# A change to a kernel

A Trainium2 kernel in raw Bass for eight cores. Each change is traced through the code before it is run; then its result is given, and at the end why.

## The inputs

From the reference program:

~~~python
kernel_name = 'mk_xattn_ffn_d2_seqx_r4_f62a4c'
~~~

The reference program's inputs, by name, type and shape, before any split over the cores:

~~~text
x: float32 [8, 256, 256]
ctx_1024: float32 [8, 256, 256]
mask_BxSxS2_bf0: bool [8, 256, 256]
L0_xattn_Wq: float32 [256, 256]
L0_xattn_bq: float32 [256]
L0_xattn_Wk: float32 [256, 256]
L0_xattn_bk: float32 [256]
L0_xattn_Wv: float32 [256, 256]
L0_xattn_bv: float32 [256]
L0_xattn_Wo: float32 [256, 256]
L0_xattn_bo: float32 [256]
L0_xattn_rel_k_table: float32 [33, 16]
L0_xattn_rel_v_table: float32 [33, 16]
L0_ffn_W_router: float32 [256, 4]
L0_ffn_W1: float32 [4, 256, 1024]
L0_ffn_b1: float32 [4, 1024]
L0_ffn_Wo: float32 [1024, 256]
L0_ffn_bo: float32 [256]
L0_ffn_ln_gamma: float32 [256]
L0_ffn_ln_beta: float32 [256]
L1_xattn_Wq: float32 [256, 256]
L1_xattn_Wk: float32 [256, 256]
L1_xattn_Wv: float32 [256, 256]
L1_xattn_Wout: float32 [256, 256]
L1_xattn_b_out: float32 [256]
L1_ffn_weight: float32 [256, 256]
~~~

## The kernel

This version passes the check below. Parts that the changes do not touch are left out, as marked.

~~~python
from contextlib import ExitStack
import numpy as np
import concourse.bass as bass
from concourse import mybir
F32 = mybir.dt.float32
BF16 = mybir.dt.bfloat16
U8 = mybir.dt.uint8
ALU = mybir.AluOpType
ACT = mybir.ActivationFunctionType
AX = mybir.AxisListType
NCORES = 8
P = 128
S, D = 256, 256
H = 16
DK = D // H
H8 = H // 2
T = S // P
C = D // P
E, I = 4, 1024
IC = I // P
R = 16
PARTS = 3
MASKED = 1.0e30
LN_EPS = 1e-5
FFN_EPS = 1e-12
BIT_EPS = 1e-8
ROUND = 1.5 * 2.0 ** 23
ROWS = 32
RG = P // ROWS
G = H // RG
STEPS = ROWS - DK
BAND = 2 * R - 1
JB = 3 * R
WIN = ROWS + JB - 1
MARGIN = R - 1
KPAD = MARGIN + S + 2 * R + 1
SCR = P * (WIN + 1)
PASSES = 4
PAIRS = H // 2
N_PAIRS = PASSES * PAIRS
S_RING, W_RING, WT_RING = 3, 3, 6
TILE = (1, 0)
KEYS = (S, S, S, P)
WARM_UP = 12
SETUP_PACKS = {
# ... lines 46 to 48 left out
KEY_PACK = dict(wk0=C * D)
KEY_PAD = C * G * P
CONTEXT_PACKS = {
# ... lines 52 to 55 left out
LATE_PACK = dict(wo0=C * D, wr=C * E, wq1=C * D, wo1=C * D, wb=C * D)
LATE_FIRST = C * D + C * E
BLOCKS = S // R
CONSTS = dict(ident=P, mask_q=BLOCKS, step_k=BLOCKS + 1, step_v=T * STEPS, tail_mask=JB - BAND, parity=2, firsts=E)
def offsets(pack, at=0):
    out = {}
    for name, n in pack.items():
        out[name] = (at, n)
        at += n
    return out, at
def heads_of(n):
    layer, hp = n // (2 * PAIRS), n % PAIRS
    if layer == 0:
        g = 2 * (hp // RG)
        return (RG * g + hp % RG, RG * (g + 1) + hp % RG)
    return (2 * hp, 2 * hp + 1)
def wt_slot(n):
    return n + n // RG
ON_SCALAR = (0, 3, 4, 9, 10, 12, 15, 16, 17, 18, 21, 22, 23, 24, 25, 28, 29, 30, 31)
SLOTS_ON_SCALAR = {wt_slot(n) for n in ON_SCALAR}
def copies(slot):
    by_scalar = sum(i in SLOTS_ON_SCALAR for i in range(slot + 1))
    return slot + 1 - by_scalar, by_scalar
ORDER_TABLE = """
    keys1 0
    scores 0, values0 0
    scores 1
    scores 2
    scores 3, probs_T 0
    scores 4, probs_T 1
    scores 5
    scores 6
    scores 7, probs_T 2, probs_T 3
    scores 8, sums 0
    scores 9, values1 0
    scores 10, inverse 0, sums 1, probs_T 4
    scores 11, probs_T 5
    scores 12, weigh 0, unload 0, probs_T 6, probs_T 7
    scores 13, inverse 1, probs_T 8, weigh 1, probs_T 9, band_T 0, unload 1, b1 0
    scores 14
    scores 15, sums 2, rel_v 0, probs_T 10, probs_T 11, out0 0, ffn_stats 0, weigh 2, inverse 2
    probs_T 12, ffn_in 0, sums 3, unload 2, probs_T 13, router 0, probs_T 14, probs_T 15, experts 0
    weigh 3, inverse 3, unload 3, up 0, up 1, band_T 1, up 2, gelu 0, rel_v 1
    up 3, out0 1, up 4, ffn_stats 1, up 5, ffn_in 1, up 6, router 1, up 7
    experts 1, gelu 1, down 0, down 1, up 8, up 9, up 10, gelu 2, ffn_out 0
    l1_stats 0, l1_in 0, up 11, up 12, down 2, up 13, gelu 3, l1_q 0, up 14
    up 15
    scores 16
    scores 17
    scores 18
    scores 19, down 3, ffn_out 1, probs_T 16, probs_T 17
    scores 20, l1_stats 1, probs_T 18, probs_T 19
# ... lines 108 to 121 left out
ORDER = [(step, int(n)) for step, n in (entry.split() for entry in ORDER_TABLE.replace("\n", ",").split(",") if entry.strip())]
NORM_KIND = {"ffn_stats": 1, "ffn_out": 2, "l1_stats": 3, "x3_stats": 4}
NORM_ORDER = [0, 1] + [T * NORM_KIND[step] + t for step, t in ORDER if step in NORM_KIND]
def norm_count(n):
    return NORM_ORDER.index(n) + 1
def _program(nc, x, mask, consts, packs, late, rows_in, b1, w1_in, wf_in, out):
    with ExitStack() as stack:
        def sb(name, shape, dt=F32):
            return stack.enter_context(nc.sbuf_tensor(name, shape, dt))
        def sem(name):
            return stack.enter_context(nc.semaphore(name))
        def dram(name, shape):
            return nc.dram_tensor(name, shape, F32, kind="Internal").ap()
        const_mem = sb("const_mem", [P, sum(CONSTS.values())])
        const_at, _ = offsets(CONSTS)
        def const(name):
            at, n = const_at[name]
            return const_mem[:, at:at + n]
# ... lines 140 to 154 left out
        wk0_mem = w1_mem[:, (E - 1) * C * I + C * I - KEY_PAD:]
        def setup(name):
            return setup_at[name]
        def chunks(ap, c=C):
            return ap.rearrange("p (c d) -> p c d", c=c)
# ... lines 160 to 163 left out
        def late_w(name):
            at, n = late_at[name]
            return late_mem[:, at:at + n].rearrange("p (c d) -> p c d", c=C)
        wo0, wr, wq1, wo1, wb = [late_w(n) for n in LATE_PACK]
        b1_sb = sb("b1_sb", [P, E * I // P])
        b1_cut = sb("b1_cut", [P, PARTS, E * I // P], BF16)
        b1_parts = sb("b1_parts", [P, I], BF16)
        rows = sb("rows", [P, 5, D])
        BO0, BF_, GAMMA, BETA, BO1 = range(5)
        wb_bf = sb("wb_bf", [P, C, D], BF16)
        dv = sb("dv", [P, 3, P])
        mxv = sb("mxv", [P, G, P])
        start_mem = sb("start_mem", [P, 2 * C * S])
        rel0 = sb("rel0", [P, C, KPAD, H8])
        rel1 = sb("rel1", [P, C, KPAD, H8])
        w0 = sb("w0", [P, C, KPAD - MARGIN, H8])
        rel = [rel0, rel1]
        probs0, key0 = [w0, rel0], [0, MARGIN]
        probs1 = rel1[:, :, :, :].rearrange("p o k h -> p (o k h)")[:, 0:W_RING * 2 * S].rearrange("p (n i k) -> p n i k", n=W_RING, i=2)
        w0_flat = w0[:, :, :, :].rearrange("p o k h -> p (o k h)")
        rel1_flat = rel1[:, :, :, :].rearrange("p o k h -> p (o k h)")
        late_at1 = W_RING * 2 * S
        x_expert = [m.rearrange("p (e c s) -> p e c s", e=E, c=C) for m in (w0_flat[:, 0:E * C * P], rel1_flat[:, late_at1:late_at1 + E * C * P])]
        late_at1 += E * C * P
        band_T = [m.rearrange("p (m q) -> p m q", m=6) for m in (start_mem[:, 0:6 * P], rel1_flat[:, late_at1:late_at1 + 6 * P])]
# ... lines 189 to 200 left out
        sm = sb("sm", [P, S_RING, 2, S])
# ... lines 202 to 204 left out
        mx = sb("mx", [P, PASSES, H])
        sums = sb("sums", [P, PASSES, H])
        inv = sb("inv", [P, H, DK])
        inv_T = sb("inv_T", [P, T, C, P])
# ... lines 209 to 212 left out
        def tokens(name):
            return sb(name, [P, T, D])
        X, XN, X1, FN, Y, X2, N2 = [tokens(n) for n in ("X", "XN", "X1", "FN", "Y", "X2", "N2")]
        XB, XG, FB, XB2, X3 = X, X1, FN, X2, Y
        o_ext = [o_ext0[:, :, :], XN[:, :, :].rearrange("p t (g q) -> p (t g) q", q=P)]
# ... lines 218 to 221 left out
        NORMS = 5 * T
# ... lines 223 to 229 left out
        PS = stack.enter_context(nc.psum_tensor("PS", [P, 8, 512], F32))
        PT, PO, SIDE_A, SIDE_B = 3, 5, 6, 7
        XT_BANK, Q_BANK, K0_BANK = (3, 7), ((4, 2), (3, 1)), (0, 4)
        K1_BANK, V1_BANK = SIDE_B, SIDE_A
        OUT = (SIDE_A, SIDE_B)
        CHAIN_A, CHAIN_B = (SIDE_A, 0), (SIDE_B, 1)
        DOWN, N2T, Q1 = ((2, 0), (SIDE_A, 0)), ((PT, 0), (SIDE_A, C * P)), ((PT + 1, 0), (SIDE_B, 0))
        def bank(n):
            return PS[:, n, :]
        def wait_copied(engine, slot):
            for signal, count in zip(wt_sbuf, copies(slot)):
                if count:
                    engine.wait_ge(signal, count)
        def copy_of(n):
            nk = KEYS[n // PAIRS] // P
            return wt[:, n % WT_RING, 0:nk, :, :], bank(PT + wt_slot(n) % 2).rearrange("p (i k q) -> p k i q", i=2, k=T)[:, 0:nk, :, :]
        def part(at, n):
            return PS[:, at[0], at[1]:at[1] + n]
        e_scr = [dram(f"e_scr{t}", (SCR * H,)) for t in range(T)]
        w_scr = [dram(f"w_scr{t}", (SCR * H,)) for t in range(T)]
        def skewed(scr, first=0, last=JB):
            return bass.AP(scr.tensor, first * H8, [[(WIN + 1) * H8, P], [SCR * H8, C], [1, (last - first) * H8]])
        def window(scr, g, first=0, halves=C):
            return bass.AP(scr.tensor, (first * SCR + ROWS * g * WIN + ROWS * g) * H8, [[WIN * H8, ROWS], [SCR * H8, halves], [1, WIN * H8]])
# ... lines 254 to 269 left out
        zeros_made, pool_consts, steps_ready, tables_cut, pool_order, dve_order = sem("zeros_made"), sem("pool_consts"), sem("steps_ready"), sem("tables_cut"), sem("pool_order"), sem("dve_order")
        xn_ready, xT_psum, xT_sbuf = sem("xn_ready"), sem("xT_psum"), sem("xT_sbuf")
        q1_sbuf = sem("q1_sbuf")
        q_psum, q_sbuf, qr_psum, band_copied, tail_made = sem("q_psum"), sem("q_sbuf"), sem("qr_psum"), sem("band_copied"), sem("tail_made")
        step_bk_made, bd_ready, mx_ready, qx_psum, q0_ready = sem("step_bk_made"), sem("bd_ready"), sem("mx_ready"), sem("qx_psum"), sem("q0_ready")
        k0_ready = [sem(f"k0_ready{half}") for half in range(2)]
        k0_psum, v0_psum, v0_ready = sem("k0_psum"), sem("v0_psum"), sem("v0_ready")
        k1_psum, k1_ready, v1_psum, v1_ready = sem("k1_psum"), sem("k1_ready"), sem("v1_psum"), sem("v1_ready")
        wscale_ready = sem("wscale_ready")
        abs_made, wb_ready, xb_ready, mask_ready = sem("abs_made"), sem("wb_ready"), sem("xb_ready"), sem("mask_ready")
        scores_psum, scored, exped, wt_psum, weighed = [sem(n) for n in ("scores_psum", "scored", "exped", "wt_psum", "weighed")]
        wt_sbuf = [sem("wt_sbuf_by_vector"), sem("wt_sbuf_by_scalar")]
        inv_ready, unloaded = sem("inv_ready"), sem("unloaded")
        tail_masked, bandT_psum, bandT_sbuf, rel_psum, oT_ready, y_psum, x1_ready = [
            sem(n) for n in ("tail_masked", "bandT_psum", "bandT_sbuf", "rel_psum", "oT_ready", "y_psum", "x1_ready")]
        fn_ready, fb_ready, xg_ready, fnT_psum, fnT_sbuf, logits, onehot, oh_psum, ohT_sbuf, x_expert_ready = [
            sem(n) for n in ("fn_ready", "fb_ready", "xg_ready", "fnT_psum", "fnT_sbuf", "logits", "onehot", "oh_psum", "ohT_sbuf", "x_expert_ready")]
        h_psum, gelu_done, ffn_psum, x2_ready, n2_ready, xb2_ready, n2T_psum, n2T_sbuf, q1_psum, q1_ready = [
            sem(n) for n in ("h_psum", "gelu_done", "ffn_psum", "x2_ready", "n2_ready", "xb2_ready", "n2T_psum", "n2T_sbuf", "q1_psum", "q1_ready")]
        y1_psum, x3_ready, am_ready, y_scaled, aq_ready, aT_psum, aT_sbuf, bit_psum, out_ready = [
            sem(n) for n in ("y1_psum", "x3_ready", "am_ready", "y_scaled", "aq_ready", "aT_psum", "aT_sbuf", "bit_psum", "out_ready")]
        block = stack.enter_context(nc.Block())
        def of_tile(u):
            return slice(TILE[u] * P, (TILE[u] + 1) * P)
        def tile(ap, u):
            return ap[of_tile(u), :]
        @block.sync
        def _(sp):
            def load_pack(n):
                sp.dma_start(pack_at[n], packs[n]).then_inc(pack_loaded[n], 16)
# ... lines 300 to 303 left out
            def zero_scratch(u):
                sp.dma_start(skewed(e_scr[u], JB, WIN + 1), v1[:, 0, :, :].rearrange("p h d -> p (h d)")).then_inc(scr_zeroed[u], 16)
# ... lines 306 to 308 left out
            for n in ("w", "v", "r"):
                load_pack(n)
            sp.dma_start(b1_sb[:, :], b1.rearrange("e (c i) -> (e c) i", i=E * I // P)).then_inc(b1_loaded, 16)
            def windows(u, origin):
                for g in range(RG):
                    k = TILE[u] * P + ROWS * g - origin
                    yield g, slice(ROWS * g, ROWS * (g + 1)), slice(k, k + WIN)
# ... lines 316 to 323 left out
            for step, u in ORDER:
                if step == "unload" and u < 2 * T and u % 2 == 1:
                    t = u // 2
                    sp.wait_ge(exped, PAIRS * (t + 1))
                    for g, queries, keys in windows(t, MARGIN - key0[t]):
                        sp.dma_start(window(w_scr[t], g), probs0[t][queries, :, keys, :].rearrange("p o k h -> p o (k h)")).then_inc(w_written[t], 16)
                    sp.wait_ge(w_written[t], 16 * RG)
                    sp.dma_start(band[:, t, :, :, :].rearrange("p o j h -> p o (j h)"), skewed(w_scr[t])).then_inc(band_loaded[t], 16)
                elif step == "keys1":
                    sp.wait_ge(k1_ready, 1)
                    sp.wait_ge(k1_zeroed, 1)
                    for r in range(RG):
                        own = slice(ROWS * r, ROWS * (r + 1))
                        sp.dma_start(k1[own, r, :, :], k1_plain[own, :, :]).then_inc(k1_spread, 16)
                elif step == "b1":
                    sp.wait_ge(b1_zeroed, 1)
# ... lines 340 to 347 left out
        def _(pool):
            Gp = nc.gpsimd
            def deviation(n):
                pool.wait_ge(var_ready, norm_count(n))
                Gp.tensor_tensor(rs[:, n:n + 1], rs[:, n:n + 1], minus_half[:, :], ALU.pow).then_inc(rs_ready, 1)
            Gp.memset(ones[:, :], 1.0).then_inc(ones_made, 1)
            Gp.memset(minus_half[:, :], -0.5).then_inc(ones_made, 1)
            Gp.memset(wk0_mem, 0.0).then_inc(wk0_zeroed, 1)
            Gp.memset(k0[:, 2:RG, :, :], 0.0).then_inc(k0_zeroed[1], 1)
            Gp.memset(w0[:, :, S:, :], 0.0).then_inc(w0_zeroed, 1)
            pool.wait_ge(ones_made, 2)
            for u in range(T):
# ... lines 360 to 362 left out
            pool.wait_ge(wk0_zeroed, 1)
            Gp.tensor_copy(wk0_mem.rearrange("p (n d) -> p n d", d=ROWS)[:, :, 0:DK], wk0_plain[:, :, :].rearrange("p c (h d) -> p (c h) d", d=DK)).then_inc(wk0_padded, 1)
            pool.wait_ge(const_loaded, 16)
            Gp.tensor_copy(step_mem[:, :].rearrange("p (m i) -> p m i", i=R), step_blocks.unsqueeze(2).broadcast_to([P, BLOCKS + 1, R])).then_inc(steps_spread, 1)
            Gp.memset(rel0[:, :, :, :], 0.0).then_inc(zeros_made, 1)
            Gp.memset(rel1[:, :, :, :], 0.0).then_inc(zeros_made, 1)
            Gp.memset(k1[:, :, :, :], 0.0).then_inc(k1_zeroed, 1)
            def load_expert(e, half):
                at = slice(half * I // 2, (half + 1) * I // 2)
                pool.dma_start(w1[:, e, :, at], w1_in[e][:, at].rearrange("(c p) i -> p c i", p=P)).then_inc(w1_loaded[half], 16)
            pool.wait_ge(pack_loaded["r"], 16)
            dv_cut = setup("dv_plus").rearrange("p (j d) -> p j d", j=3)
            Gp.tensor_tensor(dv_cut, dv_cut, setup("dv_minus").unsqueeze(1).broadcast_to([P, 3, DK]), ALU.subtract).then_inc(tables_cut, 1)
            Gp.tensor_scalar(setup("mxv_minus"), setup("mxv_minus"), setup("mxv_sign"), None, ALU.mult).then_inc(tables_cut, 1)
            pool.wait_ge(tables_cut, 2)
            Gp.tensor_tensor(setup("mxv_plus"), setup("mxv_plus"), setup("mxv_minus"), ALU.add).then_inc(tables_cut, 1)
            pool.wait_ge(tables_cut, 3)
            Gp.tensor_tensor(dv[:, :, :].rearrange("p j (h d) -> p j h d", h=H8), dv_cut.unsqueeze(2).broadcast_to([P, 3, H8, DK]),
                             setup("of_head_v").unsqueeze(1).unsqueeze(3).broadcast_to([P, 3, H8, DK]), ALU.mult).then_inc(pool_consts, 1)
            Gp.tensor_tensor(mxv[:, :, :].rearrange("p g (h d) -> p g h d", h=H8), setup("mxv_plus").rearrange("p (g d) -> p g d", g=G).unsqueeze(2).broadcast_to([P, G, H8, DK]),
                             setup("of_head_x").rearrange("p (g h) -> p g h", g=G).unsqueeze(3).broadcast_to([P, G, H8, DK]), ALU.mult).then_inc(pool_consts, 1)
            pool.wait_ge(rel_loaded[0], 16 * RG)
            for e in range(E - 1):
                load_expert(e, 0)
            pool.wait_ge(k0_ready[0], RG)
            pool.wait_ge(k0_ready[1], 2 * RG)
            pool.wait_ge(q0_ready, 2)
            pool.wait_ge(pool_consts, 2)
            load_expert(E - 1, 0)
            pool.dma_start(late_mem[:, 0:LATE_FIRST], late[:, 0:LATE_FIRST]).then_inc(late_loaded[0], 16)
            pool.dma_start(rows[:, 0, :], rows_in[0:D].partition_broadcast(P)).then_inc(rows_loaded[0], 16)
            Gp.tensor_copy(v0[:, :, :, DK:ROWS], step_v.unsqueeze(2).broadcast_to([P, T, H, STEPS])).then_inc(steps_ready, 1)
            Gp.tensor_copy(ident_bf[:, :], ident).then_inc(steps_ready, 1)
            Gp.memset(b1_parts[:, :], 0.0).then_inc(b1_zeroed, 1)
            Gp.memset(oh[:, :], 0.0).then_inc(oh_zeroed, 1)
            pool.wait_ge(b1_loaded, 16)
            for i in range(PARTS):
                Gp.tensor_copy(b1_cut[:, i, :], b1_sb[:, :]).then_inc(b1_split, 1)
                if i + 1 < PARTS:
                    pool.wait_ge(b1_split, 2 * i + 1)
                    Gp.tensor_tensor(b1_sb[:, :], b1_sb[:, :], b1_cut[:, i, :], ALU.subtract).then_inc(b1_split, 1)
                    pool.wait_ge(b1_split, 2 * i + 2)
            pool.wait_ge(mask_loaded, 16 * T)
            Gp.tensor_scalar(mask_add[:, :, :], mask_u8[:, :, :], MASKED, None, ALU.mult).then_inc(pool_order, 1)
            pool.wait_ge(pool_order, 1)
            for u in range(T):
# ... lines 409 to 411 left out
            pool.wait_ge(xn_ready, T)
            Gp.tensor_tensor(XB[:, :, :], X[:, :, :], rows[:, BO0:BO0 + 1, :].broadcast_to([P, T, D]), ALU.add).then_inc(xb_ready, 1)
            pool.wait_ge(band_loaded[0], 16)
            for e in range(E):
                load_expert(e, 1)
            pool.dma_start(rows[:, 1:, :].rearrange("p r d -> p (r d)"), rows_in[D:].partition_broadcast(P)).then_inc(rows_loaded[1], 16)
            def add_row(dst, src, row, t):
                return Gp.tensor_tensor(dst[:, t, :], src[:, t, :], rows[:, row, :], ALU.add)
            for step, t in ORDER:
# ... lines 421 to 439 left out
        def _(act):
            A = nc.scalar
            def copy(dst, src):
                return A.activation(dst, src, ACT.Copy)
            act.dma_start(X[:, 1, :], tile(x, 1)).then_inc(x_loaded[1], 16)
# ... lines 445 to 448 left out
            for u in range(T):
                act.wait_ge(q_psum, C * u + 1)
                A.activation(q_plain[:, 0, of_tile(u)], bank(Q_BANK[u][0])[:, 0:P], ACT.Identity, bias=setup("bq")[:, 0:1]).then_inc(q_sbuf, 1)
            for t in range(T):
                if t == 1:
# ... lines 454 to 462 left out
            for half in range(2):
                act.wait_ge(k0_zeroed[half], 1)
            act.wait_ge(k0_psum, 2)
            for r in range(RG):
                own = slice(ROWS * r, ROWS * (r + 1))
                for g in range(2, G):
                    A.activation(k0[own, r, g, :], chunks(bank(K0_BANK[1]))[own, g - 2, :], ACT.Identity, bias=setup("bk")[own, g:g + 1]).then_inc(k0_ready[1], 1)
            for step, n in ORDER:
                if step == "scores":
                    a = n // PAIRS
                    act.wait_ge(scored, n + 1)
                    if n == 0:
                        act.wait_ge(w0_zeroed, 1)
                    if n - W_RING >= T * PAIRS:
                        act.wait_ge(wt_psum, wt_slot(n - W_RING) + 1)
                    for i, h in enumerate(heads_of(n)):
                        nk = KEYS[a]
                        dst = probs0[a][:, h // H8, key0[a]:key0[a] + S, h % H8] if a < T else probs1[:, n % W_RING, i, 0:nk]
                        ins = A.activation(dst, sm[:, n % S_RING, i, 0:nk], ACT.Exp, bias=mx[:, a, h:h + 1], scale=-1.0,
                                           accum_out=sums[:, a, h:h + 1])
                    ins.then_inc(exped, 1)
                elif step == "probs_T" and n in ON_SCALAR:
                    act.wait_ge(wt_psum, wt_slot(n) + 1)
                    if n >= WT_RING:
                        act.wait_ge(weighed, (n - WT_RING) // RG + 1)
                    copy(*copy_of(n)).then_inc(wt_sbuf[1], 1)
                elif step == "keys1":
                    act.wait_ge(k1_psum, 1)
                    copy(k1_plain[:, :, :], chunks(bank(K1_BANK))).then_inc(k1_ready, 1)
                elif step == "values1":
# ... lines 493 to 495 left out
                    for a in range(2):
                        ins = copy(v1[:, :, :, :].rearrange("p k (h a) d -> p k h a d", a=2)[:, :, :, a, a * DK:(a + 1) * DK],
                                   bank(V1_BANK).rearrange("p (k h a d) -> p k h a d", k=T, a=2, d=DK)[:, :, :, a, :])
                    ins.then_inc(v1_ready, 1)
                elif step == "band_T":
                    act.wait_ge(bandT_psum, n + 1)
                    copy(band_T[n][:, 0:4, :], bank(CHAIN_A[n]).rearrange("p (m q) -> p m q", m=4))
                    copy(band_T[n][:, 4:6, :], bank(CHAIN_B[n])[:, 0:2 * P].rearrange("p (m q) -> p m q", m=2)).then_inc(bandT_sbuf, 1)
                elif step == "ffn_in":
                    act.wait_ge(fnT_psum, n + 1)
                    copy(fn_T[n], bank(CHAIN_A[n])[:, 0:C * P].rearrange("p (c s) -> p c s", c=C)).then_inc(fnT_sbuf, 1)
                elif step == "gelu":
                    act.wait_ge(h_psum, (n + 1) * IC // 2)
                    half = n % 2
                    if n >= 2:
                        act.wait_ge(ffn_psum, n - 1)
                    A.activation(gelu_T[:, half * 4:half * 4 + 4, :], bank(SIDE_A + half).rearrange("p (i s) -> p i s", i=4), ACT.Gelu).then_inc(gelu_done, 1)
                elif step == "l1_in":
                    act.wait_ge(n2T_psum, n + 1)
                    copy(n2_T[:, :, :], part(N2T[n], C * P).rearrange("p (c s) -> p c s", c=C)).then_inc(n2T_sbuf, 1)
        @block.vector
        def _(dve):
            V = nc.vector
            done = [0]
            def after(ins):
                done[0] += 1
                ins.then_inc(dve_order, 1)
                dve.wait_ge(dve_order, done[0])
            def norm_stats(src, n):
                after(V.bn_stats(st6[:, n, :], src))
                V.memset(gate[:, n:n + 1], 0.0)
                after(V.bn_aggr(mv[:, n, :], st6[:, n, :]))
                V.tensor_scalar(rs[:, n:n + 1], mv[:, n, 1:2], FFN_EPS if n // T == NORM_KIND["ffn_out"] else LN_EPS, None, ALU.add).then_inc(var_ready, 1)
            def normed(dst, src, n):
                dve.wait_ge(rs_ready, norm_count(n))
                return V.tensor_scalar(dst, src, mv[:, n, 0:1], rs[:, n:n + 1], ALU.subtract, ALU.mult)
# ... lines 532 to 545 left out
            for u in range(T):
                dve.wait_ge(q_psum, C * u + 2)
                V.tensor_scalar(q_plain[:, 1, of_tile(u)], bank(Q_BANK[u][1])[:, 0:P], setup("bq")[:, 1:2], None, ALU.add).then_inc(q1_sbuf, 1)
            def clipped(u):
                dve.wait_ge(const_loaded, 16)
                dve.wait_ge(band_copied, u + 1)
                for o in range(C):
                    last = bank(5 + u).rearrange("p (o r h) -> p o r h", o=C, h=H8)[:, o, BAND:BAND + 1, :]
                    ins = V.tensor_tensor(band[:, u, o, BAND:JB, :], last.broadcast_to([P, JB - BAND, H8]),
                                          tail_mask.unsqueeze(2).broadcast_to([P, JB - BAND, H8]), ALU.mult)
                ins.then_inc(tail_made, 1)
            clipped(0)
            for half in range(2):
                dve.wait_ge(k0_zeroed[half], 1)
            for half in range(2):
                if half == 0:
                    dve.wait_ge(k0_psum, 1)
                    dve.wait_ge(step_bk_made, 1)
                    for r in range(RG):
                        own = slice(ROWS * r, ROWS * (r + 1))
                        V.tensor_tensor(k0[own, r, 0:2, :], chunks(bank(K0_BANK[0]))[own, :, :], step_bk[own, :, :], ALU.add).then_inc(k0_ready[0], 1)
                    clipped(1)
                dve.wait_ge(qx_psum, half + 1)
                V.tensor_tensor(q0[:, 2 * half:2 * half + 2, :].rearrange("p g (m i) -> p g m i", i=R), bank((7, 3)[half]).rearrange("p (g m i) -> p g m i", g=2, i=R),
                                mask_q.unsqueeze(1).unsqueeze(3).broadcast_to([P, 2, BLOCKS, R]), ALU.mult).then_inc(q0_ready, 1)
            def ternary_weight():
                dve.wait_ge(wscale_ready, 1)
                after(V.reciprocal(wsum[:, 1:2], wscale[:, :]))
                after(V.tensor_scalar(wb, wb, wsum[:, 1:2], ROUND, ALU.mult, ALU.add))
                after(V.tensor_scalar(wb, wb, -ROUND, 1.0, ALU.add, ALU.min))
                V.tensor_scalar(wb_bf[:, :, :], wb, -1.0, None, ALU.max).then_inc(wb_ready, 1)
            for step, n in ORDER:
                if step == "scores":
# ... lines 579 to 586 left out
                    if n >= S_RING:
                        dve.wait_ge(exped, n - S_RING + 1)
                    V.memset(gate[:, NORMS + n:NORMS + n + 1], 0.0)
                    for i, h in enumerate(heads_of(n)):
                        added = rel[u][:, h // H8, MARGIN:MARGIN + S, h % H8] if a < T else mask_add[:, u, 0:nk]
                        ins = V.tensor_tensor_reduce(out=sm[:, n % S_RING, i, 0:nk], in0=bank(n % S_RING)[:, i * S:i * S + nk], in1=added, scale=1.0,
                                                     scalar=3.0e38, op0=ALU.add, op1=ALU.min, accum_out=mx[:, a, h:h + 1])
                    ins.then_inc(scored, 1)
                elif step == "values0":
                    dve.wait_ge(v0_psum, 1)
                    V.tensor_copy(v0[:, :, :, 0:DK], bank(5).rearrange("p (k h d) -> p k h d", k=T, d=DK)).then_inc(v0_ready, 1)
                elif step == "probs_T" and n not in ON_SCALAR:
                    dve.wait_ge(wt_psum, wt_slot(n) + 1)
                    if n >= WT_RING:
                        dve.wait_ge(weighed, (n - WT_RING) // RG + 1)
                    V.tensor_copy(*copy_of(n)).then_inc(wt_sbuf[0], 1)
                elif step == "sums":
                    a, own = n // 2, slice(n % 2 * H8, (n % 2 + 1) * H8)
                    dve.wait_ge(exped, RG * (n + 1))
                    after(V.reciprocal(sums[:, a, own], sums[:, a, own]))
                    if n >= 2:
                        dve.wait_ge(wt_psum, (n - 1) * (RG + 1))
                    each = sums[:, a, own].unsqueeze(2).broadcast_to([P, H8, DK])
                    if a < T:
                        V.tensor_copy(inv[:, own, :], each).then_inc(inv_ready, 1)
                    else:
                        V.scalar_tensor_tensor(out=inv[:, own, :], in0=mx[:, a, own].unsqueeze(2).broadcast_to([P, H8, DK]), scalar=0.5 * MASKED,
                                               in1=each, op0=ALU.is_lt, op1=ALU.mult).then_inc(inv_ready, 1)
                elif step == "inverse":
                    slot = n * (RG + 1) + RG
                    dve.wait_ge(wt_psum, slot + 1)
                    V.tensor_copy(inv_T[:, n // 2 % T, n % 2, :], bank(PT + slot % 2)[:, 0:P]).then_inc(wt_sbuf[0], 1)
                elif step == "unload":
                    a, half = n // 2, n % 2
                    dve.wait_ge(weighed, n + 1)
                    if a < T:
                        own = slice(TILE[a] * P // R, (TILE[a] + 1) * P // R)
                        V.tensor_tensor(o_ext[a][:, 2 * half:2 * half + 2, :].rearrange("p g (m i) -> p g m i", i=R),
                                        bank(PO)[:, 2 * half * P:(2 * half + 2) * P].rearrange("p (g m i) -> p g m i", g=2, i=R),
                                        mask_q[:, own].unsqueeze(1).unsqueeze(3).broadcast_to([P, 2, P // R, R]), ALU.mult).then_inc(unloaded, 1)
                    else:
                        wait_copied(dve, (n + 1) * (RG + 1) - 1)
                        dve.wait_ge(y_psum, T)
                        if a > T:
                            dve.wait_ge(y1_psum, a - T)
                        V.tensor_tensor(o_T[:, half, :], bank(PO)[:, half * P:(half + 1) * P], inv_T[:, a % T, half, :], ALU.mult).then_inc(unloaded, 1)
                elif step == "band_T":
                    dve.wait_ge(band_loaded[n], 16)
                    V.tensor_tensor(band[:, n, :, BAND:JB, :], band[:, n, :, BAND:JB, :],
                                    tail_mask.unsqueeze(1).unsqueeze(3).broadcast_to([P, C, JB - BAND, H8]), ALU.mult).then_inc(tail_masked, 1)
                elif step == "rel_v":
                    dve.wait_ge(rel_psum, n + 1)
                    wait_copied(dve, 2 * (n + 1) * (RG + 1) - 1)
                    if n:
                        dve.wait_ge(y_psum, n)
                    V.tensor_tensor(o_T[:, :, :], bank(CHAIN_B[n])[:, 2 * P:4 * P].rearrange("p (o q) -> p o q", o=C), inv_T[:, n, :, :], ALU.mult).then_inc(oT_ready, 1)
                elif step == "out0":
                    dve.wait_ge(y_psum, n + 1)
                    dve.wait_ge(xb_ready, 1)
                    V.tensor_tensor(X1[:, n, :], bank(CHAIN_A[n])[:, 0:D], XB[:, n, :], ALU.add).then_inc(x1_ready, 1)
                elif step == "ffn_stats":
                    dve.wait_ge(x1_ready, n + 1)
# ... lines 649 to 663 left out
                elif step == "experts":
                    dve.wait_ge(oh_psum, n + 1)
                    V.tensor_copy(oh_T[:, n, :], bank(CHAIN_A[n])[:, 3 * P:4 * P]).then_inc(ohT_sbuf, 1)
                    dve.wait_ge(fnT_sbuf, n + 1)
                    for c in range(C):
                        V.tensor_tensor(x_expert[n][:, :, c, :], bank(CHAIN_B[n]).rearrange("p (e s) -> p e s", e=E),
                                        fn_T[n][:, c:c + 1, :].broadcast_to([P, E, P]), ALU.mult).then_inc(x_expert_ready, 1)
                elif step == "ffn_out":
                    dve.wait_ge(ffn_psum, 2 * (n + 1))
# ... lines 673 to 678 left out
                    dve.wait_ge(xg_ready, n + 1)
                    V.scalar_tensor_tensor(out=X2[:, n, :], in0=Y[:, n, :], scalar=rs[:, 4 + n:5 + n], in1=XG[:, n, :], op0=ALU.mult, op1=ALU.add).then_inc(x2_ready, 1)
                elif step == "l1_stats":
                    dve.wait_ge(x2_ready, n + 1)
# ... lines 683 to 687 left out
                elif step == "l1_q":
# ... lines 689 to 691 left out
                    if n == 0:
                        V.tensor_scalar(wscale[:, :], bank(PT + 1)[:, C * P:C * P + 1], 1.0 / (D * D), BIT_EPS, ALU.mult, ALU.add).then_inc(wscale_ready, 1)
                    ins.then_inc(q1_ready, 1)
                    if n == 0:
# ... lines 696 to 726 left out
        def _(pe):
            TE = nc.tensor
            def accumulate(dst, pairs, **kw):
                for i, (lhsT, rhs) in enumerate(pairs):
                    ins = TE.matmul(dst, lhsT, rhs, start=i == 0, stop=i == len(pairs) - 1, **kw)
                return ins
            def keep_warm(free_bank, products):
                for _ in range(products):
                    TE.matmul(bank(free_bank)[:, 0:P], ones[:, :].broadcast_to([P, P]), ones[:, :].broadcast_to([P, P]), start=True, stop=True)
# ... lines 736 to 749 left out
            def band_scores(u):
                pe.wait_ge(q_sbuf, u + 1)
                pe.wait_ge(q1_sbuf, u + 1)
                for o in range(C):
                    ins = TE.matmul(bank(5 + u)[:, o * D:(o + 1) * D], q_plain[:, o, of_tile(u)], bd, start=True, stop=True)
                ins.then_inc(qr_psum, 1)
# ... lines 756 to 758 left out
            def keys0(half):
                for gg in range(2):
                    g = 2 * half + gg
                    ins = accumulate(bank(K0_BANK[half])[:, gg * S:(gg + 1) * S], [(wk0[:, c, g * P:(g + 1) * P], ctxT[:, c, :]) for c in range(C)] + [(ident, step_k)] * half)
                ins.then_inc(k0_psum, 1)
# ... lines 764 to 772 left out
            def values(dst, w):
                for kt in range(T):
                    ins = accumulate(dst[:, kt * D:(kt + 1) * D], [(ctxT[:, c, kt * P:(kt + 1) * P], w[:, c, :]) for c in range(C)])
                return ins
            for step, n in ORDER:
                if step == "scores":
# ... lines 779 to 792 left out
                    if n >= S_RING:
                        pe.wait_ge(scored, n - S_RING + 1)
                    for i, h in enumerate(heads_of(n)):
                        if a < T:
# ... lines 797 to 817 left out
                elif step == "probs_T":
# ... lines 819 to 821 left out
                    if slot >= 2:
                        wait_copied(pe, slot - 2)
                    elif slot == 1:
                        pe.wait_ge(k0_ready[1], 2 * RG)
                    for i, h in enumerate(heads_of(n)):
                        for kt in range(KEYS[a] // P):
                            src = probs0[a][:, h // H8, key0[a] + kt * P:key0[a] + (kt + 1) * P, h % H8] if a < T else probs1[:, n % W_RING, i, kt * P:(kt + 1) * P]
                            ins = TE.transpose(bank(PT + slot % 2)[:, (i * T + kt) * P:(i * T + kt + 1) * P], src, ident)
                    ins.then_inc(wt_psum, 1)
                elif step == "weigh":
                    a, half = n // 2, n % 2
                    wait_copied(pe, wt_slot(RG * n + RG - 1))
                    if n == 0:
                        pe.wait_ge(v0_ready, 1)
                        pe.wait_ge(steps_ready, 1)
                    else:
                        pe.wait_ge(unloaded, n)
                    nk = KEYS[a] // P
                    for i in range(2):
                        for kt in range(nk):
                            for r in range(RG):
                                pair = RG * n + r
                                h = heads_of(pair)[i]
                                g = h // RG if a < T else half
                                v = (v0 if a < T else v1)[:, kt, h, :]
                                first, last = kt == 0 and (a < T or i == 0), kt == nk - 1 and (a < T or i == 1)
                                ins = TE.matmul(bank(PO)[ROWS * r:ROWS * (r + 1), g * P:(g + 1) * P], v, wt[:, pair % WT_RING, kt, i, :],
                                                start=first, stop=last, skip_group_check=True)
                    ins.then_inc(weighed, 1)
                elif step == "inverse":
                    slot, half = n * (RG + 1) + RG, n % 2
                    pe.wait_ge(inv_ready, n + 1)
                    wait_copied(pe, slot - 2)
                    TE.transpose(bank(PT + slot % 2)[:, 0:P], inv[:, half * H8:(half + 1) * H8, :].rearrange("p h d -> p (h d)"), ident).then_inc(wt_psum, 1)
                elif step == "band_T":
                    if n == 0:
                        pe.wait_ge(k1_ready, 1)
                        pe.wait_ge(v1_ready, 1)
                    pe.wait_ge(tail_masked, n + 1)
                    for m in range(6):
                        o, j = m // 3, m % 3
                        dst = bank(CHAIN_A[n])[:, m * P:(m + 1) * P] if m < 4 else bank(CHAIN_B[n])[:, (m - 4) * P:(m - 3) * P]
                        ins = TE.transpose(dst, band[:, n, o, R * j:R * (j + 1), :].rearrange("p j h -> p (j h)"), ident)
                    ins.then_inc(bandT_psum, 1)
                elif step == "rel_v":
                    pe.wait_ge(bandT_sbuf, n + 1)
                    pe.wait_ge(unloaded, 2 * (n + 1))
                    pe.wait_ge(pool_consts, 2)
                    for o in range(C):
                        ins = accumulate(bank(CHAIN_B[n])[:, (2 + o) * P:(3 + o) * P],
                                         [(mxv[:, 2 * o + gg, :], o_ext[n][:, 2 * o + gg, :]) for gg in range(2)] + [(dv[:, j, :], band_T[n][:, 3 * o + j, :]) for j in range(3)])
                    ins.then_inc(rel_psum, 1)
                elif step == "out0":
                    pe.wait_ge(oT_ready, n + 1)
                    pe.wait_ge(late_loaded[0], 16)
                    accumulate(bank(CHAIN_A[n])[:, 0:D], [(o_T[:, o, :], wo0[:, o, :]) for o in range(C)]).then_inc(y_psum, 1)
                elif step == "ffn_in":
                    pe.wait_ge(fn_ready, n + 1)
# ... lines 880 to 882 left out
                elif step == "router":
                    pe.wait_ge(fnT_sbuf, n + 1)
                    accumulate(bank(CHAIN_A[n])[:, 2 * P:2 * P + E], [(fn_T[n][:, c, :], wr[:, c, :]) for c in range(C)]).then_inc(logits, 1)
                elif step == "experts":
                    pe.wait_ge(onehot, n + 1)
                    for e in range(E):
                        TE.transpose(bank(CHAIN_B[n])[:, e * P:(e + 1) * P], oh[:, e:e + 1].broadcast_to([P, P]), ident)
                    TE.transpose(bank(CHAIN_A[n])[:, 3 * P:4 * P], oh[:, :], ident).then_inc(oh_psum, 1)
                elif step == "up":
                    t, i = n // IC, n % IC
# ... lines 893 to 903 left out
                elif step == "down":
                    pe.wait_ge(wf_loaded, 16)
                    if n == 0:
                        pe.wait_ge(scored, T * PAIRS)
                    pe.wait_ge(gelu_done, n + 1)
                    for i in range(n % 2 * IC // 2, (n % 2 + 1) * IC // 2):
                        ins = TE.matmul(part(DOWN[n // 2], D), gelu_T[:, i, :], wf[:, i, :], start=i == 0, stop=i == IC - 1)
                    ins.then_inc(ffn_psum, 1)
                elif step == "l1_in":
                    pe.wait_ge(n2_ready, n + 1)
                    if n == 0:
                        wait_copied(pe, 2 * T * (RG + 1) - 1)
                    for c in range(C):
                        ins = TE.transpose(part(N2T[n], C * P)[:, c * P:(c + 1) * P], N2[:, n, c * P:(c + 1) * P], ident)
                    ins.then_inc(n2T_psum, 1)
                elif step == "l1_q":
                    pe.wait_ge(n2T_sbuf, n + 1)
                    pe.wait_ge(gelu_done, 2 * n + 2)
                    if n == 0:
                        pe.wait_ge(abs_made, 1)
                        TE.matmul(bank(PT + 1)[:, C * P:C * P + 1], ones[:, :].broadcast_to([P, P]), wsum[:, 0:1], start=True, stop=True)
# ... lines 925 to 928 left out
                elif step == "out1":
                    pe.wait_ge(q1_ready, T)
                    for o in range(C):
                        pe.wait_ge(unloaded, 2 * (T + n) + o + 1)
                        ins = TE.matmul(bank(OUT[n])[:, 2 * P:4 * P], o_T[:, o, :], wo1[:, o, :], start=o == 0, stop=o == C - 1)
                    ins.then_inc(y1_psum, 1)
                elif step == "bit":
# ... lines 936 to 941 left out
                    pe.wait_ge(wb_ready, 1)
                    accumulate(bank(OUT[n])[:, 2 * P:4 * P], [(a_qT[:, c, :], wb_bf[:, c, :]) for c in range(C)]).then_inc(bit_psum, 1)
def image(a):
    return np.ascontiguousarray(a.reshape(-1, P, a.shape[1]).transpose(1, 0, 2).reshape(P, -1))
# ... lines 946 to 958 left out
def kernel(**inputs):
# ... lines 960 to 964 left out
    def zeros(*shape):
        return np.zeros(shape, np.float32)
# ... lines 967 to 976 left out
    mxv_plus, mxv_minus, of_head_x = zeros(P, G, DK), zeros(P, G, DK), zeros(P, G, H8)
# ... lines 978 to 983 left out
    mxv_sign = np.where(row == ROWS - 1, 1.0, -1.0)[:, None]
# ... lines 985 to 1003 left out
        own = {"x": np.ascontiguousarray(w["x"][core]), "mask": np.ascontiguousarray(w["mask_BxSxS2_bf0"][core])}
# ... lines 1005 to 1009 left out
    def given(n):
        a = maps[0][f"in_{n}"]
        return nc.dram_tensor(f"in_{n}", a.shape, mybir.dt.from_np(a.dtype), kind="ExternalInput").ap()
    result = nc.dram_tensor("out", (S, D), F32, kind="ExternalOutput").ap()
# ... lines 1014 to 1018 left out
~~~

## The check

Each version is built for the chip and then run in the instruction-level simulator with its race detector on. The run must end, and the outputs must be finite and agree with the reference within bounds. A version can fail by a data race, a semaphore race, a deadlock, NaN or inf, wrong values, a read of memory that it has not written, or a refusal by the build. The simulator fills memory that was never written with NaN and refuses most reads of bytes that still belong to an earlier tile.

## Change 1, to the kernel above

~~~diff
--- before.py
+++ after.py
@@ -70,7 +70,9 @@
         return (RG * g + hp % RG, RG * (g + 1) + hp % RG)
     return (2 * hp, 2 * hp + 1)
 def wt_slot(n):
-    return n + n // RG
+    return n + max(n - T * PAIRS, 0) // RG
+def inv_slot(n):
+    return wt_slot(RG * n + RG - 1) + 1
 ON_SCALAR = (0, 3, 4, 9, 10, 12, 15, 16, 17, 18, 21, 22, 23, 24, 25, 28, 29, 30, 31)
 SLOTS_ON_SCALAR = {wt_slot(n) for n in ON_SCALAR}
 def copies(slot):
@@ -86,16 +88,16 @@
     scores 5
     scores 6
     scores 7, probs_T 2, probs_T 3
-    scores 8, sums 0
+    scores 8
     scores 9, values1 0
-    scores 10, inverse 0, sums 1, probs_T 4
+    scores 10, probs_T 4
     scores 11, probs_T 5
     scores 12, weigh 0, unload 0, probs_T 6, probs_T 7
-    scores 13, inverse 1, probs_T 8, weigh 1, probs_T 9, band_T 0, unload 1, b1 0
+    scores 13, probs_T 8, weigh 1, probs_T 9, band_T 0, unload 1, total 0, b1 0
     scores 14
-    scores 15, sums 2, rel_v 0, probs_T 10, probs_T 11, out0 0, ffn_stats 0, weigh 2, inverse 2
-    probs_T 12, ffn_in 0, sums 3, unload 2, probs_T 13, router 0, probs_T 14, probs_T 15, experts 0
-    weigh 3, inverse 3, unload 3, up 0, up 1, band_T 1, up 2, gelu 0, rel_v 1
+    scores 15, rel_v 0, probs_T 10, probs_T 11, out0 0, ffn_stats 0, weigh 2
+    probs_T 12, ffn_in 0, unload 2, probs_T 13, router 0, probs_T 14, probs_T 15, experts 0
+    weigh 3, unload 3, total 1, up 0, up 1, band_T 1, up 2, gelu 0, rel_v 1
     up 3, out0 1, up 4, ffn_stats 1, up 5, ffn_in 1, up 6, router 1, up 7
     experts 1, gelu 1, down 0, down 1, up 8, up 9, up 10, gelu 2, ffn_out 0
     l1_stats 0, l1_in 0, up 11, up 12, down 2, up 13, gelu 3, l1_q 0, up 14
@@ -173,6 +175,7 @@
         wb_bf = sb("wb_bf", [P, C, D], BF16)
         dv = sb("dv", [P, 3, P])
         mxv = sb("mxv", [P, G, P])
+        last_row = sb("last_row", [P, 2, P])
         start_mem = sb("start_mem", [P, 2 * C * S])
         rel0 = sb("rel0", [P, C, KPAD, H8])
         rel1 = sb("rel1", [P, C, KPAD, H8])
@@ -279,7 +282,7 @@
         abs_made, wb_ready, xb_ready, mask_ready = sem("abs_made"), sem("wb_ready"), sem("xb_ready"), sem("mask_ready")
         scores_psum, scored, exped, wt_psum, weighed = [sem(n) for n in ("scores_psum", "scored", "exped", "wt_psum", "weighed")]
         wt_sbuf = [sem("wt_sbuf_by_vector"), sem("wt_sbuf_by_scalar")]
-        inv_ready, unloaded = sem("inv_ready"), sem("unloaded")
+        inv_ready, unloaded, total_psum, total_inverse = sem("inv_ready"), sem("unloaded"), sem("total_psum"), sem("total_inverse")
         tail_masked, bandT_psum, bandT_sbuf, rel_psum, oT_ready, y_psum, x1_ready = [
             sem(n) for n in ("tail_masked", "bandT_psum", "bandT_sbuf", "rel_psum", "oT_ready", "y_psum", "x1_ready")]
         fn_ready, fb_ready, xg_ready, fnT_psum, fnT_sbuf, logits, onehot, oh_psum, ohT_sbuf, x_expert_ready = [
@@ -381,13 +384,15 @@
                              setup("of_head_v").unsqueeze(1).unsqueeze(3).broadcast_to([P, 3, H8, DK]), ALU.mult).then_inc(pool_consts, 1)
             Gp.tensor_tensor(mxv[:, :, :].rearrange("p g (h d) -> p g h d", h=H8), setup("mxv_plus").rearrange("p (g d) -> p g d", g=G).unsqueeze(2).broadcast_to([P, G, H8, DK]),
                              setup("of_head_x").rearrange("p (g h) -> p g h", g=G).unsqueeze(3).broadcast_to([P, G, H8, DK]), ALU.mult).then_inc(pool_consts, 1)
+            Gp.tensor_scalar(last_row[:, :, :].rearrange("p g (h d) -> p (g h) d", h=H8), setup("of_head_x")[:, 0:2 * H8].unsqueeze(2).broadcast_to([P, 2 * H8, DK]),
+                             setup("mxv_sign"), 0.0, ALU.mult, ALU.max).then_inc(pool_consts, 1)
             pool.wait_ge(rel_loaded[0], 16 * RG)
             for e in range(E - 1):
                 load_expert(e, 0)
             pool.wait_ge(k0_ready[0], RG)
             pool.wait_ge(k0_ready[1], 2 * RG)
             pool.wait_ge(q0_ready, 2)
-            pool.wait_ge(pool_consts, 2)
+            pool.wait_ge(pool_consts, 3)
             load_expert(E - 1, 0)
             pool.dma_start(late_mem[:, 0:LATE_FIRST], late[:, 0:LATE_FIRST]).then_inc(late_loaded[0], 16)
             pool.dma_start(rows[:, 0, :], rows_in[0:D].partition_broadcast(P)).then_inc(rows_loaded[0], 16)
@@ -478,8 +483,8 @@
                     for i, h in enumerate(heads_of(n)):
                         nk = KEYS[a]
                         dst = probs0[a][:, h // H8, key0[a]:key0[a] + S, h % H8] if a < T else probs1[:, n % W_RING, i, 0:nk]
-                        ins = A.activation(dst, sm[:, n % S_RING, i, 0:nk], ACT.Exp, bias=mx[:, a, h:h + 1], scale=-1.0,
-                                           accum_out=sums[:, a, h:h + 1])
+                        counted = dict(accum_out=sums[:, a, h:h + 1]) if a >= T else {}
+                        ins = A.activation(dst, sm[:, n % S_RING, i, 0:nk], ACT.Exp, bias=mx[:, a, h:h + 1], scale=-1.0, **counted)
                     ins.then_inc(exped, 1)
                 elif step == "probs_T" and n in ON_SCALAR:
                     act.wait_ge(wt_psum, wt_slot(n) + 1)
@@ -604,16 +609,16 @@
                     a, own = n // 2, slice(n % 2 * H8, (n % 2 + 1) * H8)
                     dve.wait_ge(exped, RG * (n + 1))
                     after(V.reciprocal(sums[:, a, own], sums[:, a, own]))
-                    if n >= 2:
-                        dve.wait_ge(wt_psum, (n - 1) * (RG + 1))
+                    if n >= 2 * T + 2:
+                        dve.wait_ge(wt_psum, inv_slot(n - 2) + 1)
                     each = sums[:, a, own].unsqueeze(2).broadcast_to([P, H8, DK])
-                    if a < T:
-                        V.tensor_copy(inv[:, own, :], each).then_inc(inv_ready, 1)
-                    else:
-                        V.scalar_tensor_tensor(out=inv[:, own, :], in0=mx[:, a, own].unsqueeze(2).broadcast_to([P, H8, DK]), scalar=0.5 * MASKED,
-                                               in1=each, op0=ALU.is_lt, op1=ALU.mult).then_inc(inv_ready, 1)
+                    V.scalar_tensor_tensor(out=inv[:, own, :], in0=mx[:, a, own].unsqueeze(2).broadcast_to([P, H8, DK]), scalar=0.5 * MASKED,
+                                           in1=each, op0=ALU.is_lt, op1=ALU.mult).then_inc(inv_ready, 1)
+                elif step == "total":
+                    dve.wait_ge(total_psum, n + 1)
+                    V.reciprocal(inv_T[:, n, :, :], bank(CHAIN_A[n])[:, 2 * P:4 * P].rearrange("p (o q) -> p o q", o=C)).then_inc(total_inverse, 1)
                 elif step == "inverse":
-                    slot = n * (RG + 1) + RG
+                    slot = inv_slot(n)
                     dve.wait_ge(wt_psum, slot + 1)
                     V.tensor_copy(inv_T[:, n // 2 % T, n % 2, :], bank(PT + slot % 2)[:, 0:P]).then_inc(wt_sbuf[0], 1)
                 elif step == "unload":
@@ -625,7 +630,7 @@
                                         bank(PO)[:, 2 * half * P:(2 * half + 2) * P].rearrange("p (g m i) -> p g m i", g=2, i=R),
                                         mask_q[:, own].unsqueeze(1).unsqueeze(3).broadcast_to([P, 2, P // R, R]), ALU.mult).then_inc(unloaded, 1)
                     else:
-                        wait_copied(dve, (n + 1) * (RG + 1) - 1)
+                        wait_copied(dve, inv_slot(n))
                         dve.wait_ge(y_psum, T)
                         if a > T:
                             dve.wait_ge(y1_psum, a - T)
@@ -636,7 +641,7 @@
                                     tail_mask.unsqueeze(1).unsqueeze(3).broadcast_to([P, C, JB - BAND, H8]), ALU.mult).then_inc(tail_masked, 1)
                 elif step == "rel_v":
                     dve.wait_ge(rel_psum, n + 1)
-                    wait_copied(dve, 2 * (n + 1) * (RG + 1) - 1)
+                    dve.wait_ge(total_inverse, n + 1)
                     if n:
                         dve.wait_ge(y_psum, n)
                     V.tensor_tensor(o_T[:, :, :], bank(CHAIN_B[n])[:, 2 * P:4 * P].rearrange("p (o q) -> p o q", o=C), inv_T[:, n, :, :], ALU.mult).then_inc(oT_ready, 1)
@@ -849,14 +854,24 @@
                                                 start=first, stop=last, skip_group_check=True)
                     ins.then_inc(weighed, 1)
                 elif step == "inverse":
-                    slot, half = n * (RG + 1) + RG, n % 2
-                    pe.wait_ge(inv_ready, n + 1)
+                    slot, half = inv_slot(n), n % 2
+                    pe.wait_ge(inv_ready, n - 2 * T + 1)
                     wait_copied(pe, slot - 2)
                     TE.transpose(bank(PT + slot % 2)[:, 0:P], inv[:, half * H8:(half + 1) * H8, :].rearrange("p h d -> p (h d)"), ident).then_inc(wt_psum, 1)
+                elif step == "total":
+                    if n == 0:
+                        pe.wait_ge(v1_ready, 1)
+                    else:
+                        pe.wait_ge(scored, T * PAIRS)
+                    pe.wait_ge(unloaded, 2 * (n + 1))
+                    pe.wait_ge(pool_consts, 3)
+                    for o in range(C):
+                        ins = accumulate(bank(CHAIN_A[n])[:, (2 + o) * P:(3 + o) * P], [(last_row[:, gg, :], o_ext[n][:, 2 * o + gg, :]) for gg in range(2)])
+                    ins.then_inc(total_psum, 1)
                 elif step == "band_T":
                     if n == 0:
                         pe.wait_ge(k1_ready, 1)
-                        pe.wait_ge(v1_ready, 1)
+                    pe.wait_ge(total_inverse, n + 1)
                     pe.wait_ge(tail_masked, n + 1)
                     for m in range(6):
                         o, j = m // 3, m % 3
@@ -865,8 +880,6 @@
                     ins.then_inc(bandT_psum, 1)
                 elif step == "rel_v":
                     pe.wait_ge(bandT_sbuf, n + 1)
-                    pe.wait_ge(unloaded, 2 * (n + 1))
-                    pe.wait_ge(pool_consts, 2)
                     for o in range(C):
                         ins = accumulate(bank(CHAIN_B[n])[:, (2 + o) * P:(3 + o) * P],
                                          [(mxv[:, 2 * o + gg, :], o_ext[n][:, 2 * o + gg, :]) for gg in range(2)] + [(dv[:, j, :], band_T[n][:, 3 * o + j, :]) for j in range(3)])
@@ -912,7 +925,7 @@
                 elif step == "l1_in":
                     pe.wait_ge(n2_ready, n + 1)
                     if n == 0:
-                        wait_copied(pe, 2 * T * (RG + 1) - 1)
+                        wait_copied(pe, wt_slot(T * PAIRS - 1))
                     for c in range(C):
                         ins = TE.transpose(part(N2T[n], C * P)[:, c * P:(c + 1) * P], N2[:, n, c * P:(c + 1) * P], ident)
                     ins.then_inc(n2T_psum, 1)
~~~

### Trace

1. The hunks, in order.
 - `wt_slot` becomes `n + max(n - T * PAIRS, 0) // RG`, and `inv_slot` is new.
 - `ORDER_TABLE` drops sums 0..3 and inverse 0..3, and adds `total 0` and `total 1`.
 - `last_row` [P, 2, P] is a new SBUF tensor; `total_psum` and `total_inverse` are new semaphores.
 - Pool writes `last_row` as a third `pool_consts` increment, and its later wait rises from 2 to 3.
 - ScalarE's Exp drops `accum_out` for a < T.
 - VectorE `sums` loses its layer 0 branch; a new `total` step takes a reciprocal from bank(CHAIN_A[n]) into `inv_T`.
 - `inverse`, `unload` and `rel_v` on VectorE get new counts or waits.
 - TensorE `inverse` and `l1_in` get new counts; a `total` step is added; `band_T` exchanges its `v1_ready` wait for `total_inverse`; `rel_v` loses two waits.

2. Slot arithmetic. T = 2 and PAIRS = 8, so T * PAIRS = 16. `wt_slot` gives 0..15 for pairs 0..15, then 16..19 for 16..19, 21 for 20, and 31 + 15 // 4 = 34 for 31. `inv_slot(4)` = wt_slot(19) + 1 = 20, and `inv_slot(7)` = 35. The sequence 0..35 has no gap and no duplicate.

 `copies(15)` counts 0, 3, 4, 9, 10, 12, 15 on ScalarE, which is 7, and 9 on VectorE. Those are the counts layer 0 produces without inverse copies. The `l1_in` wait on slot 15 therefore covers both PT banks. The first use of bank 4 is still slot 1, guarded by `k0_ready[1]`. Slot numbering closes.

3. `inv_ready` now has increments only from sums 4..7, and TensorE waits for `n - 2 * T + 1`, which is 1 for n = 4 and 4 for n = 7. For sums 6 the guard is wt_psum >= inv_slot(4) + 1 = 21, which is the completion of the transpose that reads the same half of `inv`. Sums 4 and 5 have no earlier reader of `inv` left, since layer 0 no longer writes it. The counts agree.

4. Pool's new instruction. `setup("of_head_x")[:, 0:2 * H8]` is 16 columns, broadcast to [P, 16, 16], and the output view of [P, 2, 128] is also [P, 16, 16]. The scalar operand is `setup("mxv_sign")`, already used as a pointer scalar by an earlier Pool instruction, and the second scalar is 0.0. All operands are SBUF, so GpSimd's lack of a PSUM port is not touched. mxv_sign is 1 on row 31 of each group of 32 and -1 elsewhere, so mult then max with 0 keeps that row only, provided of_head_x is nonnegative (its fill is left out). The layout that places setup memory is left out; the wait for 3 before `load_expert(E - 1, 0)` covers the new reader. The tensor adds 1 KiB per partition, and the whole total cannot be formed from the printed lines.

5. Bank use of `total`. CHAIN_A = (6, 0). `total 0` writes columns 256..511 of bank 6, and `band_T 0` writes all 512 columns of bank 6 with m = 0..3. `band_T` must not overwrite columns 256..511 before VectorE has read them, which is the purpose of `pe.wait_ge(total_inverse, n + 1)` in `band_T`. For n = 1, `total 1` stands in the row `weigh 3, unload 3, total 1, up 0, up 1, band_T 1`, so total comes first there.

6. Does the same hold for n = 0? The row reads: `scores 13, probs_T 8, weigh 1, probs_T 9, band_T 0, unload 1, total 0, b1 0`. `band_T 0` stands before `total 0`. TensorE's program is built by `for step, n in ORDER`, so its instruction stream holds, in this order:
 - band_T 0: `k1_ready >= 1`, `total_inverse >= 1`, `tail_masked >= 1`, six transposes;
 - then total 0: `v1_ready >= 1`, `unloaded >= 2`, `pool_consts >= 3`, four matmuls, `then_inc(total_psum, 1)`.

7. Who can raise `total_inverse` to 1? The only increment is on VectorE: `V.reciprocal(inv_T[:, n, :, :], ...).then_inc(total_inverse, 1)`, preceded by `dve.wait_ge(total_psum, n + 1)`. For n = 0 that needs total_psum >= 1. The only increment of `total_psum` is on TensorE in the `total` branch, after the band_T 0 wait in the same stream.

 So TensorE waits at band_T 0 for VectorE's total 0, and VectorE's total 0 waits for a TensorE instruction queued behind that wait. Could TensorE pass its own wait? The Trainium skill's TensorE page says only LDWEIGHTS is pulled ahead and that matmuls remain in program order; the `wait_ge` sits in the stream ahead of every instruction of total 0. No path goes round it.

8. Is the wait conditional? In `band_T`, `pe.wait_ge(k1_ready, 1)` is indented under `if n == 0:`, while `pe.wait_ge(total_inverse, n + 1)` is at the branch's own level, so it applies to n = 0 with value 1. A hidden earlier `total 0` cannot exist: the left-out table rows come after `scores 20`, and the printed diff shows total 0 once. The cycle is closed.

9. Is band_T 0 reached without an earlier failure? Scores 0..13 on ScalarE lose only the accumulator output; `exped` still increments once per pair. weigh 0 waits for slot 3 and weigh 1 for slot 7, each produced by probs_T copies before them in the table. unload 0 raises `unloaded` to 1, which weigh 1 waits for. Nothing in that prefix uses `sums` or `inv`. TensorE arrives at band_T 0 on every schedule, and VectorE goes on to unload 1, then stops at total 0.

10. Remaining places. VectorE `rel_v` waits for `total_inverse`, a semaphore with one incrementing engine. TensorE `rel_v` drops `unloaded` and `pool_consts`; total n takes both earlier on the same queue, and band_T n additionally waits on the inverse. V.reciprocal has one PSUM input and an SBUF output, which VectorE may do. No race found here would be met before step 7's stop.

11. Weighing: a certain circular wait at the first trip of band_T stands ahead of every merely possible fault in left-out lines. The forecast is that TensorE and VectorE stop on `total_inverse` and `total_psum`, and the run does not end.

Verdict before the run: it deadlocks (chance of passing: 3 in 100).

### Result

The version deadlocked.

~~~text
DeadlockException: Deadlock detected!
simulate(): machine quiescent with 13 timeline(s) still parked — deadlock:
  Core 0: DVE waits for PE, PE waits for DVE.
  Core 0: DVE is stuck at I-596 (Reciprocal, kernel.py:619): total_psum (Sem188) is 0 and must be >= 1. PE I-1197 (Matmult, kernel.py:736) would add 1, but comes 11 instructions after I-1184, where PE is stuck; 1 more instruction would add to it.
  Core 0: PE is stuck at I-1184 (EventSemaphore, just before kernel.py:879): total_inverse (Sem189) is 0 and must be >= 1. DVE I-596 (Reciprocal, kernel.py:619) would add 1, but DVE is stuck at it; 1 more instruction would add to it.
  Core 0: SP is stuck at I-101 (DMACopy, kernel.py:332): exped 
~~~

## Trying a fix

Steps 6 to 8 found this fault. PE stuck at I-1184 is `band_T 0` waiting for total_inverse (Sem189); DVE I-596 is the reciprocal of `total 0`; PE I-1197, whose increment of total_psum (Sem188) it needs, stands behind that wait. The row must place `total 0` before `band_T 0`.

~~~diff
--- before.py
+++ after.py
@@ -94,5 +94,5 @@
     scores 11, probs_T 5
     scores 12, weigh 0, unload 0, probs_T 6, probs_T 7
-    scores 13, probs_T 8, weigh 1, probs_T 9, band_T 0, unload 1, total 0, b1 0
+    scores 13, probs_T 8, weigh 1, probs_T 9, unload 1, total 0, band_T 0, b1 0
     scores 14
     scores 15, rel_v 0, probs_T 10, probs_T 11, out0 0, ffn_stats 0, weigh 2
~~~

With `unload 1` and `total 0` first, TensorE raises total_psum before it waits for total_inverse, and bank 6 is read before `band_T 0` overwrites it. SP still loads the band at `unload 1`, before VectorE needs it, and the pair for n = 1 already has this order. No count changes. The remaining risk is a value fault in the row chosen by `last_row`, or a hidden wait that relied on the removed sums. Chance of passing: 80 in 100.

The patched version passed the check.

The run confirms that the new order ends the circular wait and that no second fault lay behind it in this check; the patched version was not run on a chip. The patch cures the fault and keeps every line of the change's engine code. It costs TensorE no overlap that the change had left: `band_T 0`'s transposes wait for `total_inverse`, and `total 0` waits for `unloaded >= 2`, so with the change's waits they come after `unload 1` in any order that can end. The row for n = 1 already has the right order, so no other place needs mending.

## Why change 1 failed

The rule comes from the code: TensorE and VectorE each build their stream in `for step, n in ORDER`, so a step that waits for another engine's answer must stand behind the step that asks for it.

Before the change `band_T 0` had no wait for `total_inverse`: layer 0 took its inverses through the PT banks, and no `total` step used columns 256..511 of bank 6. `v1_ready` kept the transposes behind ScalarE's read of that bank.

A chip would hang as well (not run): by the Trainium skill's PSUM page VectorE's queue is strict FIFO and matmuls keep program order, so nothing passes either wait.

The trace in hindsight. Step 7 decided it, with steps 6 and 8, which hold.

Step 4 rested partly on unprinted lines: "mxv_sign is 1 on row 31 of each group of 32" needs the definition of `row`, and the fill of `of_head_x` is left out. Step 3 relies on `sums 4..7`, whose table rows are left out. Step 9's claim that TensorE reaches `band_T 0` is confirmed by the message. The patched version keeps the slot counts, `last_row`, and the dropped `rel_v` waits, so its pass settles those doubts for the simulator, though no run tested any of those hunks alone.

To carry over. When a change adds a semaphore wait to a step and a new step that feeds it, and one order table drives several engines' streams, find both steps in the table for each index. Where the feeding step itself needs an instruction of the waiting engine, check that this instruction stands ahead of the wait in that engine's stream.
